# A change to a kernel

A Trainium2 kernel in raw Bass. Each change is traced through the code before it is run; then its result is given, and at the end why.

## The inputs

The reference program's inputs, by name, type and shape:

~~~text
x: float32 [4, 256, 128]
ctx_1024: float32 [4, 1601, 128]
fside_BxSxS2_0: float32 [4, 256, 1601]
mask_Bx1x1xS2_ff0: float32 [4, 1, 1, 1601]
L0_attn_Wqkv: float32 [384, 128]
L0_attn_Wo: float32 [128, 128]
L0_xattn_Wq: float32 [4, 128, 16, 64]
L0_xattn_Wk: float32 [4, 128, 16, 64]
L0_xattn_Wv: float32 [4, 128, 16, 64]
L0_xattn_Wo: float32 [4, 16, 64, 128]
L0_xattn_Wth: float32 [4, 1, 32]
L0_xattn_bth: float32 [4, 32]
L0_xattn_Wto: float32 [4, 32, 1]
L0_xattn_bto: float32 [4, 1]
L0_xattn_Wf1: float32 [4, 128, 512]
L0_xattn_bf1: float32 [4, 512]
L0_xattn_Wf2: float32 [4, 512, 128]
L0_xattn_bf2: float32 [4, 128]
L0_ffn_Wg: float32 [8, 128]
L0_ffn_W1: float32 [8, 256, 128]
L0_ffn_W2: float32 [8, 128, 256]
L0_ffn_W3: float32 [8, 256, 128]
~~~

## The kernel

This version passes the check below. Parts that the changes do not touch are left out, as marked.

~~~python
from contextlib import ExitStack
import concourse.bass as bass
from concourse import mybir
F32 = mybir.dt.float32
ALU = mybir.AluOpType
ACT = mybir.ActivationFunctionType
P = 128
B, S, D, T = 4, 256, 128, 1601
FT = S // P
L, HEADS, HD, HID = 4, 16, 64, 32
STEPS = L * B
PAIRS = HEADS // 2
UNITS = HEADS * FT
TT = -(-T // P)
LAST = T - (TT - 1) * P
TG = 4
CUT = 1024
FILT, FB = 512, 4
SH, SHD, GH = 16, 8, 4
SG = SH // GH
E, EH, CAP = 8, 256, 128
# ... lines 22 to 55 stand in the diff
    return p, parity
# ... lines 57 to 62 stand in the diff
            return ctx.enter_context(nc.sbuf_tensor(name, shape, F32))
        def sem(name):
            return ctx.enter_context(nc.semaphore(name))
        psum = ctx.enter_context(nc.psum_tensor("banks", [P, 8, 512], F32))
        ident = sb("ident", [P, P])
        half = sb("half", [P, 8])
        coef = sb("coef", [P, 2, (STEPS + 1) * HID])
        negc = sb("negc", [P, (STEPS + 1) * HID])
        nbto = sb("nbto", [P, STEPS + 1])
        xs = sb("xs", [P, STEPS + B, FT, D])
        dist = sb("dist", [P, 2, FT, T])
        maskb = sb("maskb", [P, T])
        nmask = sb("nmask", [P, T])
        relu = sb("relu", [P, 2, FT, T])
        nb_next = sb("nb_next", [P, FT, T])
        nb_cur = sb("nb_cur", [P, FT, T])
# ... lines 79 to 102 stand in the diff
        vv = sb("vv", [P, TILES])
        sd = sb("sd", [P, TILES])
        rs = sb("rs", [P, TILES])
        def sems(*names):
            return [sem(n) for n in names]
# ... lines 108 to 115 stand in the diff
                         "std_ready", "x_written", "xn_done")
        (scores, scored, exped, turned, turn_copied, on_done, rinv_done, mm, mm_copied,
         relu_done, term_done) = sems("scores", "scored", "exped", "turned", "turn_copied",
                                      "on_done", "rinv_done", "mm", "mm_copied", "relu_done", "term_done")
        (sa_qkv, sa_rope, sa_turned, sa_qkT, sa_qm, sa_scores, sa_scored, sa_exp, sa_pT, sa_pTc,
         sa_pv, sa_on, sa_oT, sa_oTc, sa_y) = sems(
            "sa_qkv", "sa_rope", "sa_turned", "sa_qkT", "sa_qm", "sa_scores", "sa_scored", "sa_exp", "sa_pT",
            "sa_pTc", "sa_pv", "sa_on", "sa_oT", "sa_oTc", "sa_y")
        (mo_x, mo_xT, mo_xTc, mo_sc, mo_scc, mo_max, mo_e, mo_w, mo_wT, mo_wTc, mo_h, mo_sil, mo_g, mo_y,
         mo_acc, out_ready) = sems(
            "mo_x", "mo_xT", "mo_xTc", "mo_sc", "mo_scc", "mo_max", "mo_e", "mo_w", "mo_wT", "mo_wTc", "mo_h",
            "mo_sil", "mo_g", "mo_y", "mo_acc", "out_ready")
        sa_x = sb("sa_x", [P, FT, D])
        sa_xT = sb("sa_xT", [P, S])
        cos = sb("cos", [P, FT, 2 * D])
        sin = sb("sin", [P, FT, 2 * D])
        wqkvT = sb("wqkvT", [P, 3 * D])
        woT = sb("woT", [P, D])
# ... lines 134 to 140 stand in the diff
        v_sa = flatT[:, 1536:1792].rearrange("p (a b) -> p a b", a=2)
        qkT = flatT[:, 1792:2304].rearrange("p (a b) -> p a b", a=2)
        o_sa = flatT[:, 2304:2560].rearrange("p (a b) -> p a b", a=2)
        oT_sa = flatT[:, 2560:2816]
        qm = flatV[:, 0:1024].rearrange("p (a b) -> p a b", a=GH)
# ... lines 146 to 151 left out
        flatR = relu[:, :, :, :].rearrange("p a b c -> p (a b c)")
# ... lines 153 to 156 left out
        x2 = flatD[:, 0:1024].rearrange("p (a b) -> p a b", a=TILES)
        acc = flatD[:, 1024:2048].rearrange("p (a b) -> p a b", a=TILES)
# ... lines 159 to 174 left out
        def tiles_of(g):
            return range(4 * g, min(4 * g + 4, TT))
        def rows_of(t):
            return P if t < TT - 1 else LAST
# ... lines 179 to 182 left out
        def _(sp):
            sp.sem_inc(scored, 2)
            sp.sem_inc(turned, 2 * TG)
            sp.sem_inc(turn_copied, 2)
            sp.sem_inc(on_done, 4)
            sp.sem_inc(mm_copied, 2)
            sp.sem_inc(term_done, 2)
# ... lines 190 to 194 left out
            sp.dma_start(maskb[:], d["mask"][0].to_broadcast([P, T])).then_inc(mask_ld, 16)
            sp.dma_start(dist[:, 0], f_tiles[0]).then_inc(dist_ld, 16)
            sp.wait_ge(nmask_done, 1)
            sp.dma_start(maskb[:], d["mask"][1].to_broadcast([P, T])).then_inc(mask_ld, 16)
            with sp.Fori(0, B) as b:
                sp.dma_start(sa_xT[:], d["xT"][b]).then_inc(xT_ld, 16)
                sp.dma_start(sa_x[:], x_tiles[b]).then_inc(x_ld, 16)
                sp.wait_ge(x_written, b + 1)
                apart(sp)
# ... lines 204 to 236 stand in the diff
                sp.dma_start(wexp[:, e], d["wexp"][e]).then_inc(exp_ld[e], 16)
            for e in range(2, E):
                sp.wait_ge(mo_y, 2 * (e - 1))
                sp.dma_start(wexp[:, e % 2], d["wexp"][e]).then_inc(exp_ld[e % 2], 16)
# ... lines 241 to 246 stand in the diff
            pool.wait_ge(half_set, 1)
            def root(n, width):
# ... lines 249 to 258 stand in the diff
            def turn(out, in_, k=P):
                return nc.tensor.transpose(out, in_, ident[0:k, 0:k])
            pe.wait_ge(const_ld, 16 * 7)
            with pe.Fori(0, B) as b:
                pe.wait_ge(xT_ld, 16 * (b + 1))
                for ft in range(FT):
                    mat(psum[:, 6 + ft, 0:3 * D], sa_xT[:, ft * P:(ft + 1) * P], wqkvT[:], start=True, stop=True
                        ).then_inc(sa_qkv, 1)
                pe.wait_ge(sa_rope, b + 1)
                for a in range(2):
                    for ft in range(FT):
                        last = turn(psum[:, 6, (2 * a + ft) * P:(2 * a + ft + 1) * P], qkr[:, ft, a * D:(a + 1) * D])
                last.then_inc(sa_turned, 1)
                with pe.Fori(0, SG) as g:
                    group = b * SG + g
                    for h in range(GH):
                        pe.wait_ge(sa_qm, GH * group + h + 1)
                        mat(psum[:, h, 0:P], qm[:, h, 0:P], qkT[:, 1, 0:P], start=True, stop=True)
                        mat(psum[:, h, P:3 * P], qm[:, h, P:2 * P], qkT[:, 1, :], start=True, stop=True
                            ).then_inc(sa_scores, 1)
                    for h in range(GH):
# ... lines 280 to 282 left out
                        for c in range(3):
                            last = turn(psum[:, 4 + h % 2, c * P:(c + 1) * P], s_sa[:, h, c * P:(c + 1) * P])
                        last.then_inc(sa_pT, 1)
                    pe.wait_ge(sa_pTc, GH * group + GH)
                    for h in range(GH):
                        vs = [v_sa[:, ft, bass.ds(g * (GH * SHD) + h * SHD, SHD)] for ft in range(FT)]
                        o = [psum[:, 7, (a * GH + h) * SHD:(a * GH + h + 1) * SHD] for a in range(2)]
                        mat(o[0], pT_sa[:, h, 0:P], vs[0], start=True, stop=True)
                        mat(o[1], pT_sa[:, h, P:2 * P], vs[0], start=True, stop=False)
                        last = mat(o[1], pT_sa[:, h, 2 * P:3 * P], vs[1], start=False, stop=True)
                    last.then_inc(sa_pv, 1)
                pe.wait_ge(sa_on, (b + 1) * SG)
                for ft in range(FT):
                    last = turn(psum[:, 6, ft * P:(ft + 1) * P], o_sa[:, ft, :])
                last.then_inc(sa_oT, 1)
                pe.wait_ge(sa_oTc, b + 1)
                for ft in range(FT):
                    last = mat(psum[:, 7, ft * P:(ft + 1) * P], oT_sa[:, ft * P:(ft + 1) * P], woT[:],
# ... lines 301 to 345 stand in the diff
                        for f in range(FB):
                            last = mat(ps[:, ft * P:(ft + 1) * P], hT[:, f, ft * P:(ft + 1) * P], wf2[:, f, :],
                                       start=(f == 0), stop=(f == FB - 1))
# ... lines 349 to 356 stand in the diff
                        z = min(a + 512, hi)
                        last = mat(psum[:, 2 * c + i, 0:z - a],
                                   qk_sb[:, parity, k // 2, (k % 2) * P:(k % 2 + 1) * P], ctxT[:, a:z],
                                   start=True, stop=True)
                    last.then_inc(scores, 1)
            def unit_turn(s, u, k, groups):
                n = s * UNITS + u
                for g in groups:
                    if g == 0:
                        pe.wait_ge(exped, n + 1)
                    pe.wait_ge(turn_copied, TG * n + g + 1)
                    for i, t in enumerate(tiles_of(g)):
# ... lines 369 to 415 stand in the diff
            last.then_inc(mo_xT, 1)
            pe.wait_ge(mo_xTc, 1)
            pe.wait_ge(gate_ld, 16)
            for c in range(2):
                last = mat(psum[0:E, 2 + c, :], wgT, x2T[:, c * 512:(c + 1) * 512], start=True, stop=True)
            last.then_inc(mo_sc, 1)
            for e in range(E):
# ... lines 423 to 425 left out
                for hh in range(2):
                    for c in range(2):
# ... lines 428 to 430 left out
                        for a in range(2):
                            last = mat(psum[:, 2 * (i % 2) + a, :],
# ... lines 433 to 452 left out
        def _(act):
            fun = nc.scalar.activation
            def bias_relu(n, buf, slot, first):
                act.wait_ge(term_done, n + 1)
# ... lines 457 to 460 left out
            with act.Fori(0, B * SG) as group:
# ... lines 462 to 470 left out
                for h in range(GH):
                    act.wait_ge(sa_pT, GH * group + h + 1)
                    fun(pT_sa[:, h, :], psum[:, 4 + h % 2, 0:3 * P], ACT.Copy).then_inc(sa_pTc, 1)
            def unit_exp(s, u, k):
                n = s * UNITS + u
# ... lines 476 to 478 left out
            def unit_copy(s, u, k, groups):
                n = s * UNITS + u
                for g in groups:
                    act.wait_ge(turned, TG * (n + 2) + g + 1)
                    if g == 0:
                        act.wait_ge(on_done, n + 3)
                    ts = tiles_of(g)
                    m = rows_of(ts[-1])
# ... lines 487 to 493 stand in the diff
                    bias_relu((s + 1) * HID + u, k % 2, dist[:, (s + 1) % 2], False)
                    if go:
                        unit_copy(s, u - 1, (k - 1) % 4, (0, 1))
                    unit_exp(s, u, k)
                    if go:
                        unit_copy(s, u - 1, (k - 1) % 4, (2, 3))
            with act.Fori(0, STEPS) as s:
                act.wait_ge(dist_ld, 16 * (s + 2))
                pairs_of(s, pair, act.Fori)
                unit_copy(s, UNITS - 1, 3, range(TG))
            act.wait_ge(mo_max, 1)
            fun(ex8, sc8, ACT.Exp, bias=sm8[:, 0:1]).then_inc(mo_e, 1)
            for i in range(4 * E):
# ... lines 507 to 509 left out
                fun(sil[:, i % 2, 0:512], psum[:, 2 * (i % 2), :], ACT.Silu).then_inc(mo_sil, 1)
        @block.vector
        def _(dve):
            v = nc.vector
            chain = {"base": 0, "n": 0}
            def link(ins):
                chain["n"] += 1
                ins.then_inc(dve_chain, 1)
                dve.wait_ge(dve_chain, chain["base"] + chain["n"])
            def norm(n, src, width, before, after, out, done):
                for t in range(width):
                    last = v.bn_stats(bn[:, t, :], src(t))
                link(last)
                apart(dve)
                for t in range(width):
                    last = v.bn_aggr(mv[:, t, :], bn[:, t, :])
                link(last)
                v.tensor_scalar(vv[:, 0:width], mv[:, 0:width, 1], before, None, ALU.add).then_inc(var_ready, 1)
                dve.wait_ge(std_ready, n + 1)
                link(v.tensor_scalar(rs[:, 0:width], sd[:, 0:width], after, None, ALU.add))
                link(v.reciprocal(rs[:, 0:width], rs[:, 0:width]))
# ... lines 531 to 543 stand in the diff
                    last.then_inc(term_done, 1)
            v.memset(q_sb[:], 0.0)
            dve.wait_ge(coef_ld, 16 * 4)
            v.tensor_scalar(negc[:], negc[:], -1.0, None, ALU.mult)
            link(v.tensor_scalar(nbto[:], nbto[:], -1.0, None, ALU.mult))
            dve.wait_ge(mask_ld, 16)
            v.tensor_scalar(nmask[:], maskb[:], -1.0, nbto[:, 0:1], ALU.mult, ALU.add).then_inc(nmask_done, 1)
            dve.wait_ge(nmask_done, 1)
            for ft in range(FT):
                last = v.tensor_copy(nb_next[:, ft, :], nmask[:])
            link(last)
            dve.wait_ge(const_ld, 16 * 7)
            setup = chain["n"]
            with dve.Fori(0, B) as b:
                chain["base"], chain["n"] = setup + b * CHAIN_SA, 0
                dve.wait_ge(sa_qkv, FT * (b + 1))
                for ft in range(FT):
                    ps = psum[:, 6 + ft, 0:2 * D]
# ... lines 562 to 567 left out
                v.tensor_tensor(qkr, rot1, rot2, ALU.add).then_inc(sa_rope, 1)
# ... lines 569 to 571 left out
                with dve.Fori(0, SG) as g:
# ... lines 573 to 576 left out
                    for h in range(GH):
                        dve.wait_ge(sa_scores, GH * group + h + 1)
                        for a, (lo, hi) in enumerate(((0, P), (P, 3 * P))):
                            apart(dve)
                            v.tensor_tensor_reduce(out=s_sa[:, h, lo:hi], in0=psum[:, h, lo:hi],
                                                   in1=cmask[:, lo:hi], scale=1.0, scalar=BIG, op0=ALU.add,
                                                   op1=ALU.min, accum_out=nm_sa[:, a, h:h + 1]).then_inc(sa_scored, 1)
                    for i in range(2):
                        bias_term(2 * group + i, i, False)
# ... lines 586 to 588 left out
                    v.tensor_tensor(o_sa[:, :, bass.ds(g * GH * SHD, GH * SHD)].rearrange("p a (h c) -> p a h c", c=SHD),
                                    psum[:, 7, 0:2 * GH * SHD].rearrange("p (a h c) -> p a h c", a=2, c=SHD),
                                    ri_sa[:].rearrange("p a (h o) -> p a h o", o=1).to_broadcast([P, 2, GH, SHD]),
                                    ALU.mult).then_inc(sa_on, 1)
                dve.wait_ge(sa_oT, b + 1)
                v.tensor_copy(oT_sa, psum[:, 6, 0:S]).then_inc(sa_oTc, 1)
                dve.wait_ge(sa_y, b + 1)
                dve.wait_ge(x_ld, 16 * (b + 1))
                link(v.tensor_tensor(xcur[:], sa_x[:], psum[:, 7, 0:S].rearrange("p (a c) -> p a c", a=2), ALU.add))
                norm(b, lambda t: xcur[:, t, :], FT, 1e-5, 0.0, lambda t: xs[:, b, t, :], x_written)
                chain_sa = chain["n"]
# ... lines 600 to 624 stand in the diff
                        last = v.tensor_scalar(hT[:, f, :], ps[:, i * S:(i + 1) * S], bf1[:, f:f + 1], 0.0,
                                               ALU.add, ALU.max)
                last.then_inc(mm_copied, 1)
            def unit_add(s, u, k):
                n = s * UNITS + u
                dve.wait_ge(turned, TG * (n + 1))
                for c, (lo, hi) in enumerate(((0, CUT), (CUT, T))):
                    dve.wait_ge(scores, 2 * n + c + 1)
# ... lines 633 to 635 left out
                    v.tensor_tensor_reduce(
                        out=prob[:, k % 2, lo:hi],
                        in0=psum[:, 2 * c:2 * c + 2, :].rearrange("p a b -> p (a b)")[:, 0:hi - lo],
                        in1=nb_cur[:, k % 2, lo:hi], scale=1.0, scalar=BIG if c == 0 else nmA[:, k:k + 1],
# ... lines 640 to 688 stand in the diff
                    if name == "Y2":
                        dve.wait_ge(mm, n + 1)
                        v.tensor_tensor(xs[:, s + B], xcur[:],
                                        psum[:, bank, 0:S].rearrange("p (a c) -> p a c", a=2), ALU.add
# ... lines 693 to 705 stand in the diff
            norm(first, lambda t: xs[:, STEPS + t // FT, t % FT, :], TILES, 0.0, 1e-6, lambda t: x2[:, t, :], mo_n)
            dve.wait_ge(mo_n, 1)
            link(v.tensor_tensor(acc.rearrange("p t d -> p (t d)"), x2.rearrange("p t d -> p (t d)"),
                                 xs[:, 0:B].rearrange("p b t d -> p (b t d)"), ALU.add))
            norm(first + 1, lambda t: acc[:, t, :], TILES, 1e-5, 0.0, lambda t: x2[:, t, :], mo_x)
# ... lines 711 to 713 left out
            v.tensor_copy(x2T, psum[:, 0:2, :].rearrange("p a b -> p (a b)")).then_inc(mo_xTc, 1)
            dve.wait_ge(mo_sc, 1)
            v.tensor_copy(sc8, psum[0:E, 2:4, :].rearrange("p a b -> p (a b)"))
            link(v.tensor_copy(work, psum[0:E, 2:4, :].rearrange("p a b -> p (a b)")))
            for r in range(CAP // 8):
                link(v.max(top8[:], work))
                if r == 0:
                    v.tensor_scalar(sm8[:, 0:1], top8[:, 0:1], -1.0, None, ALU.mult).then_inc(mo_max, 1)
# ... lines 722 to 728 left out
            v.tensor_scalar(w8, w8, sm8[:, 2:3], None, ALU.mult).then_inc(mo_w, 1)
            def gate(i):
# ... lines 731 to 734 left out
                v.tensor_tensor(gat[:, hh, c * 512:(c + 1) * 512], sil[:, i % 2, 0:512],
                                psum[:, 2 * (i % 2) + 1, :], ALU.mult).then_inc(mo_g, 1)
            for e in range(E):
# ... lines 738 to 744 left out
                for c in range(2):
                    dve.wait_ge(mo_y, 2 * e + c + 1)
                    for i in range(4):
                        t = 4 * c + i
                        last = v.scalar_tensor_tensor(out=acc[:, t, :], in0=psum[:, 4 + c, i * P:(i + 1) * P],
                                                      scalar=wT[:, t, e:e + 1], in1=acc[:, t, :],
                                                      op0=ALU.mult, op1=ALU.add)
                    last.then_inc(mo_acc, 1)
            dve.wait_ge(mo_acc, 2 * E)
            norm(first + 2, lambda t: acc[:, t, :], TILES, 1e-5, 0.0, lambda t: yout[:, t, :], out_ready)
def kernel(**inputs):
    import numpy as np
    import concourse.bacc as bacc
    from concourse.bass_utils import run_bass_kernel_spmd as run
    def f(name):
# ... lines 760 to 768 stand in the diff
    pos = np.arange(S, dtype=np.float32)
    freq = np.exp(-np.float32(np.log(10000.0)) * np.arange(0, SHD, 2, dtype=np.float32) / np.float32(SHD))
    angle = np.repeat(pos[:, None] * freq[None, :].astype(np.float32), 2, axis=1)
    sign = np.tile(np.array([-1.0, 1.0], np.float32), SHD // 2)
    wide = lambda a: np.tile(a.astype(np.float32), (1, 2 * SH)).reshape(FT, P, 2 * D).transpose(1, 0, 2)
    upper = np.where(np.arange(P)[None, :] > np.arange(P)[:, None], 1e30, 0.0).astype(np.float32)
    cmask = np.concatenate([upper, np.zeros((P, P), np.float32), upper], axis=1)
# ... lines 776 to 784 stand in the diff
        "bto": f("L0_xattn_bto").reshape(L)[steps].reshape(1, -1),
        "wf1": f("L0_xattn_Wf1"), "wf2": f("L0_xattn_Wf2").reshape(L, FB, P, D).transpose(0, 2, 1, 3),
        "bf1": f("L0_xattn_bf1").reshape(L, FB, P).transpose(0, 2, 1), "bf2": f("L0_xattn_bf2").reshape(L, 1, D),
        "wgT": f("L0_ffn_Wg").T,
        "wexp": np.concatenate([W1.transpose(0, 2, 1), W3.transpose(0, 2, 1), W2T], axis=2),
        "ident": np.eye(P, dtype=np.float32), "hmask": hmask.astype(np.float32), "cmask": cmask,
        "cos": wide(np.cos(angle)), "sin": wide(np.sin(angle) * sign),
    }
    arrays = {n: np.ascontiguousarray(a) for n, a in arrays.items()}
    nc = bacc.Bacc("TRN2", target_bir_lowering=False, num_devices=1)
    d = {n: nc.dram_tensor("in_" + n, a.shape, F32, kind="ExternalInput").ap() for n, a in arrays.items()}
    d["out"] = nc.dram_tensor("out", (B, S, D), F32, kind="ExternalOutput").ap()
    build(nc, d)
    return run(nc, [{"in_" + n: a for n, a in arrays.items()}], core_ids=[0]).results[0]["out"]
~~~

## The check

Each version is built for the chip and then run in the instruction-level simulator with its race detector on. The run must end, and the outputs must be finite and agree with the reference within bounds. A version can fail by a data race, a semaphore race, a deadlock, NaN or inf, wrong values, a read of memory that it has not written, or a refusal by the build. The simulator fills memory that was never written with NaN and refuses most reads of bytes that still belong to an earlier tile. The race detector takes semaphore waits and drains, with what follows from them, as order. Queue order serves between TensorE's matmuls and transposes, except in the row-tile case below; on another engine it does not order a compute instruction's write after an earlier compute instruction's read, whatever the distance. It also counts as data races, when nothing orders them, two engines on one PSUM bank and 32-partition quadrant, reads included; two matmuls from different row tiles of one tiling mode into one bank and quadrant; and two Pool instructions in which different Q7 cores both read or both write the same 16 partitions, the cores being counted from each operand's start partition. A wait on an engine's compute instruction covers its earlier compute instructions. Most reads of SBUF or PSUM bytes last written under another tensor's name are refused, padding included.

## Change 1, to the kernel above

~~~diff
--- before.py
+++ after.py
@@ -22,34 +22,34 @@
 TOK = B * S
 TILES = TOK // P
 BIG = 3.0e38
-START = ["XN1", "Q0", "QK0", "V0", "V1", "V2"]
-FIRST = [(None, "V3", "Q"), (None, "QK0", "V0"), ("PV", "V1", None), ("PV", "V2", None)]
-MIDDLE = [("PV", "V3", "Q"), ("PV", "QK", "V0"), ("PV", "OT", "V1"), ("PV", "Y", "V2")]
-FINAL = [("PV", "V3", None), ("PV", None, None), ("PV", "OT", None), ("PV", "Y", None)]
-TAIL = ["PV", "PV", "OT", "Y0", "XN2", "H0", "H1", "Y2"]
+START = ["XN1", "Q0", "QK0"]
+FIRST = [(None, "VO0", "Q"), (None, "QK0", None), ("PV", None, None), ("PV", None, None)]
+MIDDLE = [("PV", "VO", "Q"), ("PV", "QK", None), ("PV", "OT", None), ("PV", "Y", None)]
+FINAL = [("PV", "VO", None), ("PV", "XN1", None), ("PV", "OT", "Q"), ("PV", "Y", "QK")]
+TAIL = ["PV", "PV", "OT0", "Y0", "XN2", "H0", "H1", "Y2"]
 def flat(kind):
     return [name for slot in kind for name in slot if name]
-BASE_FIRST = len(START)
 PER_PAIR = len(flat(MIDDLE))
-BASE_MIDDLE = BASE_FIRST + len(flat(FIRST)) - PER_PAIR
+BASE_MIDDLE = len(flat(FIRST)) - PER_PAIR
 BASE_TAIL = BASE_MIDDLE + PER_PAIR * (PAIRS - 1) + len(flat(FINAL))
 TASKS = BASE_TAIL + len(TAIL)
-assert BASE_FIRST % 2 == BASE_MIDDLE % 2 == PER_PAIR % 2 == 0
 NORMS = 2
 CHAIN_SA = 3 + 4
 CHAIN_STEP = 2 * 4 + 1
 QK_AT = flat(MIDDLE).index("QK")
 def pairs_of(s, emit, each_j):
-    emit(s, 0, 0, FIRST, BASE_FIRST, 2)
-    emit(s, 1, 1, MIDDLE, BASE_MIDDLE + PER_PAIR, BASE_FIRST + flat(FIRST).index("QK0"))
+    def middle(p, half, kind, qk_task=None):
+        emit(s, p, half, kind, BASE_MIDDLE + PER_PAIR * p, (BASE_MIDDLE + PER_PAIR * half) % 2,
+             BASE_MIDDLE + PER_PAIR * (p - 1) + QK_AT if qk_task is None else qk_task)
+    emit(s, 0, 0, FIRST, 0, 0, None)
+    middle(1, 1, MIDDLE, flat(FIRST).index("QK0"))
     with each_j(1, PAIRS // 2 - 1) as j:
         for half in range(2):
-            p = 2 * j + half
-            emit(s, p, half, MIDDLE, BASE_MIDDLE + PER_PAIR * p, BASE_MIDDLE + PER_PAIR * (p - 1) + QK_AT)
-    for p, kind in ((PAIRS - 2, MIDDLE), (PAIRS - 1, FINAL)):
-        emit(s, p, p % 2, kind, BASE_MIDDLE + PER_PAIR * p, BASE_MIDDLE + PER_PAIR * (p - 1) + QK_AT)
+            middle(2 * j + half, half, MIDDLE)
+    middle(PAIRS - 2, 0, MIDDLE)
+    middle(PAIRS - 1, 1, FINAL)
 def pair_of(name, p, parity):
-    if name in ("Q", "QK", "QK0", "V0", "V1", "V2"):
+    if name in ("Q", "QK", "QK0"):
         return p + 1, 1 - parity
     if name in ("OT", "Y"):
         return p - 1, 1 - parity
@@ -57,6 +57,8 @@
 def weights_row(s, p):
     step, pair = (s, p) if p < PAIRS else (s + 1, p - PAIRS)
     return (step // B * PAIRS + pair) % (L * PAIRS)
+def task_number(s, local):
+    return len(START) + s * TASKS + local
 def build(nc, d):
     with ExitStack() as ctx:
         def sb(name, shape):
@@ -79,24 +81,24 @@
         ctxT = sb("ctxT", [P, T])
         prob = sb("prob", [P, 2, T])
         probT = sb("probT", [P, 2, TT, P])
-        val = sb("val", [P, 2, TT, P])
-        wqkv = sb("wqkv", [P, 2, 3, P])
-        wo = sb("wo", [P, 2, P])
+        ctxN = sb("ctxN", [P, TT, P])
+        wpair = sb("wpair", [P, 2, 5, P])
+        vo = sb("vo", [P, 2, 2, P])
         wf1 = sb("wf1", [P, FILT])
         wf2 = sb("wf2", [P, FB, D])
         bf1 = sb("bf1", [P, FB])
         bf2 = sb("bf2", [P, D])
         xcur = sb("xcur", [P, FT, D])
         xn = sb("xn", [P, FT, D])
-        xnT = sb("xnT", [P, S])
+        xnT = sb("xnT", [P, 2, S])
         q_sb = sb("q_sb", [P, 2, S])
         qk_sb = sb("qk_sb", [P, 2, 2, S])
         nmA = sb("nmA", [P, 4])
         nm = sb("nm", [P, 4])
         rsum = sb("rsum", [P, 4])
         rinv = sb("rinv", [P, 4])
-        On = sb("On", [P, 2, FT, P])
-        OT = sb("OT", [P, S])
+        On = sb("On", [P, 2, 4, P])
+        OT = sb("OT", [P, 4, P])
         hT = sb("hT", [P, FB, S])
         bn = sb("bn", [P, TILES, 6])
         mv = sb("mv", [P, TILES, 2])
@@ -108,8 +110,7 @@
         (const_ld, coef_ld, x_ld, xT_ld, out_st) = sems("const_ld", "coef_ld", "x_ld", "xT_ld", "out_st")
         (dist_ld, gate_ld, sa_ri, mo_n, carried) = sems("dist_ld", "gate_ld", "sa_ri", "mo_n", "carried")
         w_ld = sems("w_ld0", "w_ld1")
-        wo_ld = sems("wo_ld0", "wo_ld1")
-        (mask_ld, ctx_ld, ffn_ld) = sems("mask_ld", "ctx_ld", "ffn_ld")
+        (mask_ld, ctxT_ld, ctxN_ld, ffn_ld) = sems("mask_ld", "ctxT_ld", "ctxN_ld", "ffn_ld")
         exp_ld = sems("expert_ld0", "expert_ld1")
         (half_set, coef_neg, nmask_done, nb_copied, dve_chain, var_ready, std_ready, x_written,
          xn_done) = sems("half_set", "coef_neg", "nmask_done", "nb_copied", "dve_chain", "var_ready",
@@ -134,7 +135,7 @@
         hmask = sb("hmask", [P, SH])
         cmask = sb("cmask", [P, 3 * P])
         flatT = probT[:, :, :, :].rearrange("p a b c -> p (a b c)")
-        flatV = val[:, :, :, :].rearrange("p a b c -> p (a b c)")
+        flatV = ctxN[:, :, :].rearrange("p a b -> p (a b)")
         qkr = flatT[:, 0:512].rearrange("p (a b) -> p a b", a=2)
         rot1 = flatT[:, 512:1024].rearrange("p (a b) -> p a b", a=2)
         rot2 = flatT[:, 1024:1536].rearrange("p (a b) -> p a b", a=2)
@@ -204,33 +205,39 @@
             sp.wait_ge(dist_ld, 16)
             sp.dma_start(dist[:, 1], f_tiles[1]).then_inc(dist_ld, 16)
             for p in range(2):
-                sp.dma_start(wqkv[:, p], d["wqkv"][p]).then_inc(w_ld[p], 16)
-                sp.dma_start(wo[:, p], d["wo"][p]).then_inc(wo_ld[p], 16)
-            with sp.Fori(0, STEPS) as s:
-                sp.wait_ge(x_written, B + s)
-                sp.dma_start(ctxT[:], d["ctxT"][s % B]).then_inc(ctx_ld, 16)
-                layer = s // B
+                sp.dma_start(wpair[:, p], d["wpair"][p]).then_inc(w_ld[p], 16)
+            def load_ctxT(s):
+                sp.dma_start(ctxT[:], d["ctxT"][s % B]).then_inc(ctxT_ld, 16)
+            def load_ctxN(s):
+                rows = d["ctx"][s % B]
+                whole = (TT - 1) * P
+                sp.dma_start(ctxN[:, 0:TT - 1], rows[0:whole].rearrange("(t p) d -> p t d", p=P)).then_inc(ctxN_ld, 16)
+                sp.dma_start(ctxN[0:LAST, TT - 1], rows[whole:T]).then_inc(ctxN_ld, 16)
+            def load_ffn(s):
+                layer = s // B % L
                 for dst, name in ((wf1, "wf1"), (wf2, "wf2"), (bf1, "bf1")):
                     sp.dma_start(dst[:], d[name][layer]).then_inc(ffn_ld, 16)
                 sp.dma_start(bf2[:], d["bf2"][layer].to_broadcast([P, D])).then_inc(ffn_ld, 16)
+            load_ctxT(0)
+            load_ctxN(0)
+            load_ffn(0)
+            with sp.Fori(0, STEPS) as s:
                 sp.wait_ge(dist_ld, 16 * (s + 2))
                 sp.wait_ge(relu_done, HID * (s + 1))
                 sp.dma_start(dist[:, s % 2], f_tiles[(s + 2) % B]).then_inc(dist_ld, 16)
                 sp.wait_ge(nmask_done, s + 2)
                 sp.dma_start(maskb[:], d["mask"][(s + 2) % B].to_broadcast([P, T])).then_inc(mask_ld, 16)
-                def load_wo(p):
-                    y = (BASE_TAIL + TAIL.index("Y0") if p == PAIRS - 1 else
-                         BASE_MIDDLE + PER_PAIR * (p + 1) + flat(FINAL if p == PAIRS - 2 else MIDDLE).index("Y"))
-                    sp.wait_ge(mm, s * TASKS + y + 1)
-                    sp.dma_start(wo[:, p % 2], d["wo"][weights_row(s, p + 2)]).then_inc(wo_ld[p % 2], 16)
                 for p in range(PAIRS):
-                    v3 = (BASE_FIRST + flat(FIRST).index("V3") if p == 0 else
-                          BASE_MIDDLE + PER_PAIR * p + flat(MIDDLE).index("V3"))
-                    sp.wait_ge(mm, s * TASKS + v3 + 1)
-                    sp.dma_start(wqkv[:, p % 2], d["wqkv"][weights_row(s, p + 2)]).then_inc(w_ld[p % 2], 16)
-                    if p >= 1:
-                        load_wo(p - 1)
-                load_wo(PAIRS - 1)
+                    at = (flat(FIRST).index("VO0") if p == 0 else
+                          BASE_MIDDLE + PER_PAIR * p + flat(MIDDLE).index("VO"))
+                    sp.wait_ge(mm, task_number(s, at) + 1)
+                    sp.dma_start(wpair[:, p % 2], d["wpair"][weights_row(s, p + 2)]).then_inc(w_ld[p % 2], 16)
+                sp.wait_ge(scores, 2 * UNITS * (s + 1))
+                load_ctxT(s + 1)
+                sp.wait_ge(mm, task_number(s, BASE_TAIL + 1) + 1)
+                load_ctxN(s + 1)
+                sp.wait_ge(x_written, B + s + 1)
+                load_ffn(s + 1)
             sp.wait_ge(mo_x, 1)
             sp.dma_start(wgT, d["wgT"]).then_inc(gate_ld, 16)
             for e in range(2):
@@ -241,6 +248,11 @@
             sp.wait_ge(out_ready, 1)
             sp.dma_start(d["out"].rearrange("b (t p) d -> p (b t) d", p=P), yout).then_inc(out_st, 16)
             sp.wait_ge(out_st, 16)
+            sp.wait_ge(ctxT_ld, 16 * (STEPS + 1))
+            sp.wait_ge(ctxN_ld, 16 * 2 * (STEPS + 1))
+            sp.wait_ge(ffn_ld, 16 * 4 * (STEPS + 1))
+            for ld in w_ld:
+                sp.wait_ge(ld, 16 * (STEPS * PAIRS // 2 + 1))
         @block.gpsimd
         def _(pool):
             nc.gpsimd.memset(half[:], 0.5).then_inc(half_set, 1)
@@ -249,10 +261,10 @@
                 pool.wait_ge(var_ready, n + 1)
                 nc.gpsimd.tensor_tensor(sd[:, 0:width], vv[:, 0:width], half[:, 0:width], ALU.pow
                                         ).then_inc(std_ready, 1)
-            with pool.Fori(0, B + NORMS * STEPS) as n:
+            with pool.Fori(0, B + 1 + NORMS * STEPS) as n:
                 root(n, FT)
             for n in range(3):
-                root(B + NORMS * STEPS + n, TILES)
+                root(B + 1 + NORMS * STEPS + n, TILES)
         @block.tensor
         def _(pe):
             mat = nc.tensor.matmul
@@ -301,45 +313,36 @@
                                start=True, stop=True)
                 last.then_inc(sa_y, 1)
             def task(kind, s, local, bank, p, parity):
-                n, ps = s * TASKS + local, psum[:, bank, :]
-                if kind == "XN1":
-                    pe.wait_ge(mm_copied, n + 2)
-                    pe.wait_ge(xn_done, NORMS * s + 1)
-                elif kind in ("OT", "Y", "V0", "V1", "V2", "V3", "Q", "QK", "H1"):
-                    pe.wait_ge(mm_copied, n + 1)
-                else:
-                    pe.wait_ge(mm_copied, n + 2)
+                n, ps = task_number(s, local), psum[:, bank, :]
+                pe.wait_ge(mm_copied, n + (2 if kind[-1] == "0" or kind in ("XN2", "Y2") else 1))
                 if kind[0] == "X":
-                    if kind == "XN2":
-                        pe.wait_ge(xn_done, NORMS * s + 2)
+                    pe.wait_ge(xn_done, 1 if isinstance(s, int) else NORMS * (s + 1) + (1 if kind == "XN2" else 0))
                     for ft in range(FT):
                         last = turn(ps[:, ft * P:(ft + 1) * P], xn[:, ft, :])
                 elif kind in ("Q", "Q0"):
                     pe.wait_ge(w_ld[parity], 16 * (s * (PAIRS // 2) + p // 2 + 1))
-                    last = mat(ps[:, 0:S], wqkv[:, parity, 0, :], xnT[:], start=True, stop=True)
+                    last = mat(ps[:, 0:S], wpair[:, parity, 0, :], xnT[:, 0], start=True, stop=True)
                 elif kind in ("QK", "QK0"):
-                    last = mat(ps, wqkv[:, parity, 1, :], q_sb[:, :, :].rearrange("p h c -> p (h c)"),
+                    last = mat(ps, wpair[:, parity, 1, :], q_sb[:, :, :].rearrange("p h c -> p (h c)"),
                                start=True, stop=True)
-                elif kind[0] == "V":
-                    for i, t in enumerate(tiles_of(int(kind[1]))):
-                        m = rows_of(t)
-                        last = mat(ps[0:m, i * P:(i + 1) * P], ctxT[:, t * P:t * P + m], wqkv[:, parity, 2, :],
-                                   start=True, stop=True)
-                elif kind == "OT":
+                elif kind in ("VO", "VO0"):
+                    last = mat(ps[:, 0:2 * P], wpair[:, parity, 2, :],
+                               wpair[:, parity, 3:5, :].rearrange("p h c -> p (h c)"), start=True, stop=True)
+                elif kind in ("OT", "OT0"):
                     pe.wait_ge(on_done, 4 + s * UNITS + 4 * (p + 1))
+                    for k in range(4):
+                        last = turn(ps[:, k * P:(k + 1) * P], On[:, parity, k, :])
+                elif kind in ("Y", "Y0"):
                     for ft in range(FT):
-                        last = turn(ps[:, ft * P:(ft + 1) * P], On[:, parity, ft, :])
-                elif kind in ("Y", "Y0"):
-                    pe.wait_ge(wo_ld[parity], 16 * (s * (PAIRS // 2) + p // 2 + 1))
-                    for ft in range(FT):
-                        last = mat(ps[:, ft * P:(ft + 1) * P], OT[:, ft * P:(ft + 1) * P], wo[:, parity, :],
-                                   start=True, stop=True)
+                        for h in range(2):
+                            last = mat(ps[:, ft * P:(ft + 1) * P], OT[:, 2 * h + ft, :], vo[:, parity, h, :],
+                                       start=(h == 0), stop=(h == 1))
                 elif kind[0] == "H":
                     if kind == "H0":
-                        pe.wait_ge(ffn_ld, 64 * (s + 1))
+                        pe.wait_ge(ffn_ld, 16 * 4 * (s + 1))
                     for i in range(2):
                         f = 2 * int(kind[1]) + i
-                        last = mat(ps[:, i * S:(i + 1) * S], wf1[:, f * P:(f + 1) * P], xnT[:],
+                        last = mat(ps[:, i * S:(i + 1) * S], wf1[:, f * P:(f + 1) * P], xnT[:, 1],
                                    start=True, stop=True)
                 else:
                     for ft in range(FT):
@@ -349,8 +352,8 @@
                 last.then_inc(mm, 1)
             def unit_scores(s, u, k, parity, qk_task):
                 n = s * UNITS + u
-                if k == 0:
-                    pe.wait_ge(mm_copied, s * TASKS + qk_task + 3)
+                if qk_task is not None:
+                    pe.wait_ge(mm_copied, task_number(s, qk_task) + 3)
                 for c, (lo, hi) in enumerate(((0, CUT), (CUT, T))):
                     pe.wait_ge(scored, 2 * n + c + 1)
                     for i, a in enumerate(range(lo, hi, 512)):
@@ -369,47 +372,52 @@
                         m = rows_of(t)
                         last = turn(psum[0:m, 4 + g % 2, i * P:(i + 1) * P], prob[:, k % 2, t * P:t * P + m])
                     last.then_inc(turned, 1)
-            def unit_pv(s, u, k, local, bank, parity, v3_task):
+            def unit_pv(s, u, k, local, bank):
                 n = s * UNITS + u
                 pe.wait_ge(turn_copied, TG * (n + 1) + 2)
-                pe.wait_ge(mm_copied, s * TASKS + local + 1)
-                if k == 0:
-                    pe.wait_ge(mm_copied, s * TASKS + v3_task + 3)
+                pe.wait_ge(mm_copied, task_number(s, local) + 1)
                 for t in range(TT):
-                    m, h = rows_of(t), k // 2
-                    last = mat(psum[:, bank, 0:HD], probT[0:m, k % 2, t, :],
-                               val[0:m, parity, t, h * HD:(h + 1) * HD], start=(t == 0), stop=(t == TT - 1))
+                    m = rows_of(t)
+                    last = mat(psum[:, bank, 0:P], probT[0:m, k % 2, t, :], ctxN[0:m, t, :],
+                               start=(t == 0), stop=(t == TT - 1))
                 last.then_inc(mm, 1)
-            def pair(s, p, parity, kind, base, qk_task):
+            def pair(s, p, parity, kind, base, odd, qk_task):
                 off = 0
                 for k in range(4):
                     u = 4 * p + k
-                    unit_scores(s, u, k, parity, qk_task)
-                    go = kind is not FIRST or k >= 1
-                    if go:
+                    if kind is not FIRST or k >= 1:
+                        unit_scores(s, u, k, parity, qk_task if k == 0 else None)
                         unit_turn(s, u - 1, (k - 1) % 4, (0, 1))
                     if kind[k][0]:
-                        unit_pv(s, u - 2, (k - 2) % 4, base + off, 6 + off % 2,
-                                parity if k >= 2 else 1 - parity, base + flat(kind).index("V3"))
+                        if kind is FIRST and k == 2:
+                            pe.wait_ge(ctxN_ld, 32 * (s + 1))
+                        unit_pv(s, u - 2, (k - 2) % 4, base + off, 6 + (odd + off) % 2)
                         off += 1
-                    if go:
+                    if kind is not FIRST or k >= 1:
                         unit_turn(s, u - 1, (k - 1) % 4, (2, 3))
                     for name in kind[k][1:]:
                         if name:
-                            task(name, s, base + off, 6 + off % 2, *pair_of(name, p, parity))
+                            task(name, s, base + off, 6 + (odd + off) % 2, *pair_of(name, p, parity))
                             off += 1
+            def first_scores(s):
+                pe.wait_ge(ctxT_ld, 16 * (s + 1))
+                unit_scores(s, 0, 0, 0, None)
+            for i, name in enumerate(START):
+                task(name, -1, TASKS - len(START) + i, 6 + i % 2, PAIRS, 0)
+            pe.wait_ge(mm_copied, len(START) + 2)
+            first_scores(0)
             with pe.Fori(0, STEPS) as s:
-                pe.wait_ge(ctx_ld, 16 * (s + 1))
-                for i, name in enumerate(START):
-                    task(name, s, i, 6 + i % 2, 0, 0)
                 pairs_of(s, pair, pe.Fori)
-                unit_turn(s, UNITS - 1, 3, range(TG))
                 for i, name in enumerate(TAIL):
                     at = (BASE_TAIL + i, 6 + (BASE_TAIL + i) % 2)
                     if name == "PV":
-                        unit_pv(s, UNITS - 2 + i, 2 + i, *at, 1, None)
+                        unit_pv(s, UNITS - 2 + i, 2 + i, *at)
+                        if i == 0:
+                            unit_turn(s, UNITS - 1, 3, range(TG))
                     else:
                         task(name, s, *at, PAIRS - 1, 1)
+                    if name == "Y0":
+                        first_scores(s + 1)
             pe.wait_ge(mo_x, 1)
             for t in range(TILES):
                 last = turn(psum[:, t // 4, t % 4 * P:(t % 4 + 1) * P], x2[:, t, :])
@@ -487,7 +495,7 @@
                     fun(probT[0:m, k % 2, ts[0]:ts[-1] + 1, :],
                         psum[0:m, 4 + g % 2, 0:len(ts) * P].rearrange("p (t q) -> p t q", q=P), ACT.Copy
                         ).then_inc(turn_copied, 1)
-            def pair(s, p, parity, kind, base, qk_task):
+            def pair(s, p, parity, kind, base, odd, qk_task):
                 for k in range(4):
                     u = 4 * p + k
                     go = kind is not FIRST or k >= 1
@@ -531,13 +539,13 @@
                 for t in range(width):
                     last = v.tensor_scalar(out(t), src(t), mv[:, t, 0:1], rs[:, t:t + 1], ALU.subtract, ALU.mult)
                 last.then_inc(done, 1)
-            def bias_term(n, buf, first, tiles=range(FT)):
+            def bias_term(n, buf, first, tiles=range(FT), out=nb_next):
                 if 0 in tiles:
                     dve.wait_ge(relu_done, n + 1)
                     dve.wait_ge(term_done, n + 2)
                 for ft in tiles:
                     start = nmask[:, :] if first else nb_next[:, ft, :]
-                    last = v.scalar_tensor_tensor(out=nb_next[:, ft, :], in0=relu[:, buf, ft, :],
+                    last = v.scalar_tensor_tensor(out=out[:, ft, :], in0=relu[:, buf, ft, :],
                                                   scalar=negc[:, bass.ds(n, 1)], in1=start,
                                                   op0=ALU.mult, op1=ALU.add)
                 if FT - 1 in tiles:
@@ -600,25 +608,23 @@
             assert chain_sa == CHAIN_SA, chain_sa
             after_sa = setup + B * CHAIN_SA
             def copy(kind, s, local, bank, p, parity):
-                n, ps = s * TASKS + local, psum[:, bank, :]
+                n, ps = task_number(s, local), psum[:, bank, :]
                 dve.wait_ge(mm, n + 1)
                 if kind[0] == "X":
-                    last = v.tensor_copy(xnT[:], ps[:, 0:S])
+                    last = v.tensor_copy(xnT[:, int(kind == "XN2")], ps[:, 0:S])
                 elif kind in ("Q", "Q0"):
                     for h in range(2):
                         k = slice(h * HD, (h + 1) * HD)
                         last = v.tensor_scalar(q_sb[k, h, :], ps[k, 0:S], -float(HD) ** -0.5, None, ALU.mult)
                 elif kind in ("QK", "QK0"):
                     last = v.tensor_copy(qk_sb[:, parity], ps.rearrange("p (h c) -> p h c", h=2))
-                elif kind[0] == "V":
-                    ts = tiles_of(int(kind[1]))
-                    m = rows_of(ts[-1])
-                    last = v.tensor_copy(val[0:m, parity, ts[0]:ts[-1] + 1, :],
-                                         ps[0:m, 0:len(ts) * P].rearrange("p (t c) -> p t c", c=P))
-                elif kind == "OT":
-                    last = v.tensor_copy(OT[:], ps[:, 0:S])
+                elif kind in ("VO", "VO0"):
+                    last = v.tensor_copy(vo[:, parity], ps[:, 0:2 * P].rearrange("p (h c) -> p h c", h=2))
+                elif kind in ("OT", "OT0"):
+                    last = v.tensor_copy(OT[:], ps.rearrange("p (k c) -> p k c", k=4))
                 elif kind in ("Y", "Y0"):
-                    last = v.tensor_tensor(xcur[:], xcur[:], ps[:, 0:S].rearrange("p (a c) -> p a c", a=2), ALU.add)
+                    before = xs[:, s] if isinstance(p, int) and p == 0 else xcur[:]
+                    last = v.tensor_tensor(xcur[:], before, ps[:, 0:S].rearrange("p (a c) -> p a c", a=2), ALU.add)
                 elif kind[0] == "H":
                     for i in range(2):
                         f = 2 * int(kind[1]) + i
@@ -640,49 +646,58 @@
                         op0=ALU.add, op1=ALU.min, accum_out=(nmA if c == 0 else nm)[:, k:k + 1]).then_inc(scored, 1)
             def unit_norm(s, u, k, local, bank, parity):
                 n = s * UNITS + u
-                dve.wait_ge(mm, s * TASKS + local + 1)
+                dve.wait_ge(mm, task_number(s, local) + 1)
                 v.reciprocal(rinv[:, k:k + 1], rsum[:, k:k + 1]).then_inc(rinv_done, 1)
                 dve.wait_ge(rinv_done, n + 1)
-                v.tensor_scalar(On[:, parity, k % 2, (k // 2) * HD:(k // 2 + 1) * HD],
-                                psum[:, bank, 0:HD], rinv[:, k:k + 1], None, ALU.mult
+                v.tensor_scalar(On[:, parity, k, :], psum[:, bank, 0:P], rinv[:, k:k + 1], None, ALU.mult
                                 ).then_inc(mm_copied, 1)
                 v.memset(tick[:], 0.0).then_inc(on_done, 1)
-            def pair(s, p, parity, kind, base, qk_task):
+            def pair(s, p, parity, kind, base, odd, qk_task):
                 off = 0
                 for k in range(4):
                     u = 4 * p + k
                     unit_add(s, u, k)
-                    bias_term((s + 1) * HID + u, k % 2, kind is FIRST and k == 0, [0])
+                    term = ((s + 1) * HID + u, k % 2, kind is FIRST and k == 0)
+                    out = nb_cur if kind is FINAL and k == 3 else nb_next
+                    bias_term(*term, [0], out)
+                    if kind is FINAL and k == 0:
+                        dve.wait_ge(x_written, s + 2)
+                        norm(B + 1 + NORMS * s, lambda t: xs[:, s + 1, t, :], FT, 0.0, 1e-6,
+                             lambda t: xn[:, t, :], xn_done)
                     for name in kind[k]:
                         if name == "PV":
-                            unit_norm(s, u - 2, (k - 2) % 4, base + off, 6 + off % 2,
+                            unit_norm(s, u - 2, (k - 2) % 4, base + off, 6 + (odd + off) % 2,
                                       parity if k >= 2 else 1 - parity)
                         elif name:
-                            copy(name, s, base + off, 6 + off % 2, *pair_of(name, p, parity))
+                            copy(name, s, base + off, 6 + (odd + off) % 2, *pair_of(name, p, parity))
                         off += 1 if name else 0
-                    bias_term((s + 1) * HID + u, k % 2, kind is FIRST and k == 0, [1])
+                    bias_term(*term, [1], out)
+            chain["base"], chain["n"] = after_sa, 0
+            dve.wait_ge(x_written, 1)
+            norm(B, lambda t: xs[:, 0, t, :], FT, 0.0, 1e-6, lambda t: xn[:, t, :], xn_done)
+            dve.wait_ge(term_done, HID + 2)
+            v.tensor_copy(nb_cur[:], nb_next[:]).then_inc(nb_copied, 1)
+            for i, name in enumerate(START):
+                copy(name, -1, TASKS - len(START) + i, 6 + i % 2, PAIRS, 0)
+            after_start = after_sa + chain["n"]
             with dve.Fori(0, STEPS) as s:
-                chain["base"], chain["n"] = after_sa + s * CHAIN_STEP, 0
-                dve.wait_ge(x_written, s + 1)
-                norm(B + NORMS * s, lambda t: xs[:, s, t, :], FT, 0.0, 1e-6, lambda t: xn[:, t, :], xn_done)
-                v.tensor_copy(xcur[:], xs[:, s])
+                chain["base"], chain["n"] = after_start + s * CHAIN_STEP, 0
+                dve.wait_ge(nb_copied, 1)
                 dve.wait_ge(term_done, HID * (s + 1) + 2)
-                v.tensor_copy(nb_cur[:], nb_next[:])
                 dve.wait_ge(mask_ld, 16 * (s + 2))
                 v.tensor_scalar(nmask[:], maskb[:], -1.0, nbto[:, bass.ds(s + 1, 1)], ALU.mult, ALU.add
                                 ).then_inc(nmask_done, 1)
                 dve.wait_ge(nmask_done, s + 2)
-                for i, name in enumerate(START):
-                    copy(name, s, i, 6 + i % 2, 0, 0)
                 pairs_of(s, pair, dve.Fori)
                 for i, name in enumerate(TAIL):
-                    n, bank = s * TASKS + BASE_TAIL + i, 6 + (BASE_TAIL + i) % 2
+                    local, bank = BASE_TAIL + i, 6 + (BASE_TAIL + i) % 2
+                    n = task_number(s, local)
                     if name == "XN2":
                         dve.wait_ge(mm_copied, n + 2)
-                        norm(B + NORMS * s + 1, lambda t: xcur[:, t, :], FT, 0.0, 1e-6, lambda t: xn[:, t, :],
+                        norm(B + 2 + NORMS * s, lambda t: xcur[:, t, :], FT, 0.0, 1e-6, lambda t: xn[:, t, :],
                              xn_done)
-                        dve.wait_ge(xn_done, NORMS * (s + 1))
-                        dve.wait_ge(ffn_ld, 64 * (s + 1))
+                        dve.wait_ge(xn_done, 1 + NORMS * (s + 1))
+                        dve.wait_ge(ffn_ld, 16 * 4 * (s + 1))
                         link(v.tensor_tensor(xcur[:], xcur[:],
                                              bf2[:].rearrange("p (o c) -> p o c", o=1).to_broadcast([P, FT, D]),
                                              ALU.add))
@@ -693,13 +708,13 @@
                                         ).then_inc(mm_copied, 1)
                         v.memset(tick[:], 0.0).then_inc(x_written, 1)
                     elif name == "PV":
-                        unit_norm(s, UNITS - 2 + i, 2 + i, BASE_TAIL + i, bank, 1)
+                        unit_norm(s, UNITS - 2 + i, 2 + i, local, bank, 1)
                     else:
-                        copy(name, s, BASE_TAIL + i, bank, PAIRS - 1, 1)
+                        copy(name, s, local, bank, PAIRS - 1, 1)
                 chain_step = chain["n"]
             assert chain_step == CHAIN_STEP, chain_step
-            chain["base"], chain["n"] = after_sa + STEPS * CHAIN_STEP, 0
-            first = B + NORMS * STEPS
+            chain["base"], chain["n"] = after_start + STEPS * CHAIN_STEP, 0
+            first = B + 1 + NORMS * STEPS
             dve.wait_ge(x_written, B + STEPS)
             dve.wait_ge(dist_ld, 16 * (STEPS + 2))
             dve.wait_ge(relu_done, HID * (STEPS + 1))
@@ -760,9 +775,12 @@
         return np.ascontiguousarray(inputs[name])
     x, ctx = f("x"), f("ctx_1024")
     Wq, Wk, Wv, Wo = (f("L0_xattn_W" + c) for c in "qkvo")
-    by_pair = lambda w: w.reshape(L, D, PAIRS, P).transpose(0, 2, 1, 3).reshape(L * PAIRS, D, P)
-    WkT = Wk.reshape(L, D, PAIRS, P).transpose(0, 2, 3, 1).reshape(L * PAIRS, P, D)
-    wqkv = np.stack([by_pair(Wq), WkT, by_pair(Wv)], axis=2)
+    by_pair = lambda w: w.reshape(L, D, PAIRS, P).transpose(0, 2, 1, 3)
+    turned = lambda w: w.reshape(L, D, PAIRS, P).transpose(0, 2, 3, 1)
+    wo_apart = np.zeros((L, PAIRS, 2, HD, 2, D), np.float32)
+    for h in range(2):
+        wo_apart[:, :, h, :, h, :] = Wo.reshape(L, PAIRS, 2, HD, D)[:, :, h]
+    wpair = np.concatenate([by_pair(Wq), turned(Wk), turned(Wv), wo_apart.reshape(L, PAIRS, P, 2 * D)], axis=3)
     steps = [s // B % L for s in range(STEPS + 1)]
     W1, W3, W2 = f("L0_ffn_W1"), f("L0_ffn_W3"), f("L0_ffn_W2")
     W2T = W2.transpose(0, 2, 1).reshape(E, 2, P, D).transpose(0, 2, 1, 3).reshape(E, P, 2 * D)
@@ -776,9 +794,9 @@
     hmask = np.where(np.arange(P)[:, None] // SHD == np.arange(SH)[None, :], -float(SHD) ** -0.5, 0.0)
     arrays = {
         "x": x, "xT": x.transpose(0, 2, 1), "fside": f("fside_BxSxS2_0"),
-        "mask": f("mask_Bx1x1xS2_ff0").reshape(B, 1, T), "ctxT": ctx.transpose(0, 2, 1),
+        "mask": f("mask_Bx1x1xS2_ff0").reshape(B, 1, T), "ctxT": ctx.transpose(0, 2, 1), "ctx": ctx,
         "wqkvT": f("L0_attn_Wqkv").T, "woT": f("L0_attn_Wo").T,
-        "wqkv": wqkv, "wo": Wo.reshape(L * PAIRS, P, D),
+        "wpair": wpair.reshape(L * PAIRS, P, 5, P),
         "wth": f("L0_xattn_Wth").reshape(L, HID)[steps].reshape(1, -1),
         "bth": f("L0_xattn_bth")[steps].reshape(1, -1),
         "wto": f("L0_xattn_Wto").reshape(L, HID)[steps].reshape(1, -1),
~~~

### Trace

1. The diff, in order.
   - Schedules: START, FIRST, MIDDLE, FINAL and TAIL are rewritten, V0..V3 become VO, and `task_number` adds 3 to every task count.
   - Buffers: `val` becomes `ctxN`; `wqkv` and `wo` become `wpair`; `vo` is new; `xnT`, `On` and `OT` grow.
   - Semaphores: `wo_ld` goes, and `ctx_ld` splits into `ctxT_ld` and `ctxN_ld`. `flatV` now views `ctxN`.
   - SP prefetches ctxT, ctxN, ffn and weights, with closing waits. Pool runs one more root.
   - PE: new task bodies, PV against `ctxN`, `first_scores`, and a moved last turn.
   - ACT: signature only.
   - DVE: `bias_term` gets `out`; XN1's norm moves into FINAL; the last term lands in `nb_cur`; `xcur` starts from `xs[:, s]`.
   - Host: `wpair` and `ctx` arrays.

2. Task counts. FIRST has 5 tasks and MIDDLE 9 (PV VO Q PV QK PV OT PV Y). FINAL has 10 (PV VO PV XN1 PV OT Q PV Y QK). BASE_MIDDLE = -4 and BASE_TAIL = -4+63+10 = 69, so TASKS = 77. START gets `task_number(-1, 74+i)` = 3-77+74+i = i. Pair 1 base is 5, pair 7 base is 59, and 59+10 = 69. The numbers run without a gap.

3. Can an odd 77 put two neighbouring tasks in one bank? START uses 6,7,6 and local 0 uses 6; local 76 uses 6 and the next local 0 uses 6. That task is VO0, which ends in "0" and waits `mm_copied >= n+2`. With SP's initial 2, all n earlier copies are done. Elsewhere `(odd+off)%2` equals local%2: middle odd is (-4+9*half)%2 = half, the parity of the base. A wait of n+1 frees task n-2's bank. No conflict is left.

4. Data dependencies inside slots. MIDDLE QK is index 4, so n+1 covers index 2, Q. Y at 8 covers 6, OT. FINAL Q at 6 covers 4, hence XN1 at 3; QK at 9 covers 7, hence Q; Y at 8 covers OT at 5. FIRST QK0, and TAIL's OT0 and Y0, use n+2. H0, ending in "0", waits for XN2's copy. OT for pair 6 waits on_done 4+32s+28, whose last unit is normalised in slot 1, before slot 2's OT. Each dependency is met.

5. Weights. Row 0 of the next step: Q in FINAL has p=8, parity 0, and waits 16*(4s+5). `w_ld[0]` has one initial load and four per step (p=0,2,4,6), and p=6's load brings the count to 4s+5. START computes 16*(-4+4+1) = 16. Reuse: slot p%2 is reloaded after VO of p, the last reader of `wpair` for p, since Q and QK of p ran in pair p-1. Final waits: 16*(64+1), matching 1+64 loads.

6. ctxT and first_scores. SP reloads after `scores >= 64*(s+1)`, which is every score of step s. `first_scores(s+1)` waits ctxT_ld 16*(s+2), and scored 2n+1 and 2n+2, which unit 31's adds supply. qk_sb slot 0 comes from local 68; Y0's n+2 wait already covers it. At s=15 the load and the extra scores run into banks 0..3 and nobody reads them. Later PE writes to banks 0 and 1 follow in queue order.

7. ctxN. Load 0 follows the SP loop's `x_written` wait of 4, so qm's self-attention use is over. Two DMAs share `ctxN_ld`; the wait is for their full sum 32(s+1), and the next pair is issued only after mm reaches both tail PVs. All increments are needed to meet it. Row count 65 for t=12 matches `ctxN[0:m]`. Any other views of `flatV` would lie in left-out lines; the printed `qm` 0:1024 fits in 1664. Whether a late buffer aliases ctxN while load 16 is in flight is also left out.

8. Does writing `nb_cur` in FINAL k=3 race unit 31's add on DVE? Queue order does not serve write-after-read there. Unit 31 has k%2=1 and reads only `nb_cur[:, 1, ...]`. Tile 0 is written first; its last reader, unit 30, precedes term n-1, and `term_done >= n+2` covers that. Tile 1 is written after slot 3's PV, where `dve.wait_ge(rinv_done, n+1)` waits on a DVE instruction issued after unit 31's add. A wait on an engine's compute instruction covers its earlier compute instructions. Closed for both tiles. The next step reads `nb_cur` after term_done 32(s+1)+2, that is all terms; step 0 reads it after `nb_copied`.

9. Norm numbering. Init is 4, FINAL of step s is 5+2s, XN2 is 6+2s, and the last three start at 37; Pool's loop has 4+1+32 = 37 trips. xn_done: START 1, XN1 2s+2, XN2 2s+3, as PE and DVE wait. Chain: the START norm links 4, then 9 per step from `after_start`; FINAL is traced outside the inner Fori, so `chain_step` is 9. `xs[:, s+1]` has its increment number s+2, the value waited for. `xn` is overwritten only after the preceding transpose was seen through mm. mv and vv rewrites follow the link after bn_stats.

10. xcur. Y for pair 0 occurs in `middle(1, 1, ...)`, where p-1 is the integer 0, so it reads `xs[:, s]`. In the inner loop p is not an int, and the rest accumulate on `xcur`. Between two Y copies stand rinv_done waits. XN2 waits all copies, and the bf2 add waits for xn_done 2s+3.

11. Could PE and ACT lock at the tail? PE runs pv(30), needing turn_copied 4*31+2 (unit 30's copies), then turn(31), then pv(31). ACT's copy of unit 31 needs on_done n+3, meaning norms through 29, already given in slot 3. It advances.

12. Values. VO is lhsT = turned Wv (pair dim on partitions) against the zero-separated Wo, giving Wv_h·Wo_h in [D, 2D]. Y sums h with start at h=0 per ft; each group closes before the next, so `first_mm` clearing the bank's bits does not hurt, as the Trainium skill's PSUM page describes. On index k = 2h+ft matches `OT[:, 2*h+ft]`. Normalising before the projection is linear. `wpair` width is 128*3+256 = 640.

13. Space: old buffers 5376 floats, new 5504, growth 512 bytes. The printed tensors come to about 199,000 of about 212,800 bytes. Operands are fp32, matmuls at most 512 columns.

14. ffn: load s+1 follows x_written B+s+1, after H and Y2 have read; the full 64(s+1) is waited by both PE and DVE.

15. Weighing: every printed dependency has a wait. The riskiest new access is the `nb_cur` tile 1 write, closed by `dve.wait_ge(rinv_done, n + 1)`. Residual doubt lies in any hidden views of `flatV` and of the final phase. The forecast is a pass.

Verdict before the run: it passes the check (chance of passing: 82 in 100).

### Result

The version passed the check.

## Why change 1 passed

A near version failed with a semaphore race:

~~~text
SemaphoreRace: The program ends on core 0 but no engine of the core is ordered after these semaphore increments. Wait for each on core 0 before the program ends (a plain Pool drain also waits for Pool's own DMAs):
  semaphore $114 ctxN_ld: SP (I-247) (incremented it to 544)
~~~

From that version to this one:

~~~diff
--- before.py
+++ after.py
@@ -91,5 +91,5 @@
         xcur = sb("xcur", [P, FT, D])
         xn = sb("xn", [P, FT, D])
-        xnT = sb("xnT", [P, S])
+        xnT = sb("xnT", [P, 2, S])
         q_sb = sb("q_sb", [P, 2, S])
         qk_sb = sb("qk_sb", [P, 2, 2, S])
@@ -249,4 +249,9 @@
             sp.dma_start(d["out"].rearrange("b (t p) d -> p (b t) d", p=P), yout).then_inc(out_st, 16)
             sp.wait_ge(out_st, 16)
+            sp.wait_ge(ctxT_ld, 16 * (STEPS + 1))
+            sp.wait_ge(ctxN_ld, 16 * 2 * (STEPS + 1))
+            sp.wait_ge(ffn_ld, 16 * 4 * (STEPS + 1))
+            for ld in w_ld:
+                sp.wait_ge(ld, 16 * (STEPS * PAIRS // 2 + 1))
         @block.gpsimd
         def _(pool):
@@ -317,5 +322,5 @@
                 elif kind in ("Q", "Q0"):
                     pe.wait_ge(w_ld[parity], 16 * (s * (PAIRS // 2) + p // 2 + 1))
-                    last = mat(ps[:, 0:S], wpair[:, parity, 0, :], xnT[:], start=True, stop=True)
+                    last = mat(ps[:, 0:S], wpair[:, parity, 0, :], xnT[:, 0], start=True, stop=True)
                 elif kind in ("QK", "QK0"):
                     last = mat(ps, wpair[:, parity, 1, :], q_sb[:, :, :].rearrange("p h c -> p (h c)"),
@@ -338,5 +343,5 @@
                     for i in range(2):
                         f = 2 * int(kind[1]) + i
-                        last = mat(ps[:, i * S:(i + 1) * S], wf1[:, f * P:(f + 1) * P], xnT[:],
+                        last = mat(ps[:, i * S:(i + 1) * S], wf1[:, f * P:(f + 1) * P], xnT[:, 1],
                                    start=True, stop=True)
                 else:
@@ -607,5 +612,5 @@
                 dve.wait_ge(mm, n + 1)
                 if kind[0] == "X":
-                    last = v.tensor_copy(xnT[:], ps[:, 0:S])
+                    last = v.tensor_copy(xnT[:, int(kind == "XN2")], ps[:, 0:S])
                 elif kind in ("Q", "Q0"):
                     for h in range(2):
~~~

The change prefetches one step ahead, so the last trip, s = 15, issues loads for step 16. PE's last wait for `ctxN_ld` asks for 32 * 16 = 512, while the loads raise it to 32 * 17 = 544. Only SP's new closing line `sp.wait_ge(ctxN_ld, 16 * 2 * (STEPS + 1))` asks for 544.

The near version lacks the closing waits, and its message names exactly `ctxN_ld` "incremented it to 544". The rule comes from the message: some engine of the core must be ordered after each DMA's increment before the program ends. The neighbouring lines do this for `ctxT_ld` (272), `ffn_ld` (1088) and each `w_ld` (1040).

The other differing lines guard values, by the code. XN1 of the next step now runs in FINAL, and XN2 follows in the tail. Pair 1's `Q` in FIRST still needs XN1's result. With one `xnT`, XN2 would have overwritten it. `v.tensor_copy(xnT[:, int(kind == "XN2")], ps[:, 0:S])` keeps them apart: Q reads `xnT[:, 0]` and H reads `xnT[:, 1]`. The near message does not report this; that it would give wrong values is likely, not run on its own.

The early write of `nb_cur` is safe as the trace shows: tile 0 through `dve.wait_ge(term_done, n + 2)`, tile 1 through `dve.wait_ge(rinv_done, n + 1)`.

On a chip. No chip run of this version is shown, and a pass in the simulator leaves that open.

The trace in hindsight. No single step decided it: steps 2 to 5, 8 and 9 together carried the forecast, with the counts 77, 69 and 37 confirmed on recount.

The trace left two real risks unargued. Step 5 gives the final wait only for the weights, 16 * (64 + 1) = 1040, and no step ties the surplus ctxN load to 544. Step 1 says that `xnT` grows, but no step shows why Q and H need separate halves.

Step 7 left open whether a late buffer aliases `ctxN` in left-out lines. The pass settles that for the checker only.

To carry over. When loads are moved a step ahead, compare each load semaphore's final count with the largest wait on it, and check that a value now produced a step early is not overwritten by the current step's later use of the same buffer.
